# A change to a kernel

A Trainium2 kernel in raw Bass. Each change is traced through the code before it is run; then its result is given, and at the end why.

## The inputs

From the reference program:

~~~python
kernel_name = 'mk_vit_tower_postln_d1_tok_img1024_r4_a9d4b1'
~~~

The reference program's inputs, by name, type and shape:

~~~text
x: float32 [64, 3, 96, 96]
L0_tok_g1: float32 [768]
L0_tok_b1: float32 [768]
L0_tok_W_mlp: float32 [768, 256]
L0_tok_b_mlp: float32 [256]
L0_tok_g2: float32 [256]
L0_tok_b2: float32 [256]
L0_attn_w_qkv: float32 [256, 768]
L0_attn_w_o: float32 [256, 256]
L0_attn_log_xi: float32 [16]
L0_ffn_gate_w: float32 [64, 256]
L0_ffn_gate_bias: float32 [64]
L0_ffn_eg_w: float32 [64, 128, 256]
L0_ffn_eu_w: float32 [64, 128, 256]
L0_ffn_ed_w: float32 [64, 256, 128]
L0_ffn_sg_w: float32 [256, 256]
L0_ffn_su_w: float32 [256, 256]
L0_ffn_sd_w: float32 [256, 256]
~~~

## The kernel

This version passes the check below. Parts that the changes do not touch are left out, as marked.

~~~python
from contextlib import ExitStack
import concourse.bass as bass
from concourse import mybir
F32 = mybir.dt.float32
U32 = mybir.dt.uint32
I32 = mybir.dt.int32
# ... lines 7 to 12 stand in the diff
TILES = TOK // P
PATCH = 768
PC = PATCH // P
D = 256
DC = D // P
HEADS, DH = 16, 16
HALF = HEADS // 2
CI = 8
CHUNKS = IMAGES // CI
CT = CI * SEQ
PAIRS = CI // 2
QP = 64 + SEQ
TRI = 3
GROUPS = -(-HEADS // TRI)
VW = DH + 1
EXPERTS, INTER = 64, 128
NGROUP, TOPG, TOPK = 8, 4, 6
SHARED = 256
TOK_EPS = -1e-05
LN_EPS = 1e-05
MASKED = -1e30
# ... lines 34 to 42 stand in the diff
for _name, _w in (("ident", P), ("k_heads", HALF), ("v_heads", HEADS), ("cos", SEQ), ("sin", SEQ),
                  ("causal", SEQ), ("dist", SEQ), ("decays", HEADS), ("experts", EXPERTS), ("groups", NGROUP),
                  ("before", P), ("ones", P), ("region", EXPERTS), ("tile", 2), ("pad_row", ROW)):
# ... lines 46 to 51 stand in the diff
        return
# ... lines 53 to 61 stand in the diff
            slot = (s - l) % slots
            visit = base + (s - l - slot) // slots
            if first and visit < 0 or last and visit * slots + slot >= tiles:
                continue
            step(visit * slots + slot, visit, slot)
# ... lines 67 to 72 stand in the diff
        at(s, 0, False, True)
def program(nc, patches, w_tok, rows, b1_col, g1_col, w_q, w_k, w_qs, w_ks, w_v, w_o, gate_w, log_xi,
            w_shared, d_shared, w_moe, consts, out):
    h_dram = nc.dram_tensor("h_rows", (TOK, D), F32).ap()
    v_dram = nc.dram_tensor("v_rows", (TOK, D), F32).ap()
    a_dram = nc.dram_tensor("attended_rows", (TOK, D), F32).ap()
    sent = nc.dram_tensor("dispatched_rows", (SPARE + P, ROW), F32).ap()
    sums = [nc.dram_tensor(f"sum{k}", (TOK + P, D), F32).ap() for k in range(SUMS)]
    table_dram = nc.dram_tensor("tile_table", (2 * P, T_COLS), I32).ap()
    with ExitStack() as ctx:
        def sb(name, shape, dt=F32):
            return ctx.enter_context(nc.sbuf_tensor(name, shape, dt))
        def sem(name):
            return ctx.enter_context(nc.semaphore(name))
        banks = [ctx.enter_context(nc.psum_tensor(f"bank{i}", [P, 512], F32)) for i in range(8)]
        cst = sb("cst", [P, CONST_W])
        k_of = {n: cst[:, a:a + w] for n, (a, w) in CONST_AT.items()}
        ident = k_of["ident"]
        wt = sb("wt", [P, PC, D])
        wtg = sb("wtg", [P, PC, D])
# ... lines 93 to 95 left out
        tok_bias = sb("tok_bias", [P, D])
        g2b, b2b = brow[:, D:2 * D], brow[:, 2 * D:3 * D]
        gate_b = brow[:, 3 * D:]
        wq, wk, wqs, wks = sb("wq", [P, DC, D]), sb("wk", [P, DC, D]), sb("wqs", [P, DC, P]), sb("wks", [P, DC, P])
        wv, wo = sb("wv", [P, DC, D]), sb("wo", [P, DC, D])
# ... lines 101 to 105 left out
        minus_half = sb("minus_half", [P, 1])
        hT = sb("hT", [P, DC, TOK])
        big = ctx.enter_context(ExitStack())
# ... lines 109 to 151 stand in the diff
        pT = sb("pT", [P, GROUPS, P])
        si = sb("si", [P, 2, HEADS])
# ... lines 154 to 157 left out
        h2Ts = sb("h2Ts", [P, 2, DC, P])
# ... lines 159 to 161 left out
        gm = sb("gm", [P, 2, 2, NGROUP])
        gi = sb("gi", [P, 2, NGROUP], U32)
        geq = sb("geq", [P, 2, TOPG, NGROUP])
        t8 = sb("t8", [P, 2, 8])
        ti = sb("ti", [P, 2, 8], U32)
        teq = sb("teq", [P, 2, TOPK, EXPERTS])
        tpl = sb("tpl", [P, 2, TOPK, EXPERTS])
        tsum = sb("tsum", [P, 2, 2])
        chosen = sb("chosen", [P, 2, EXPERTS])
        place = sb("place", [P, 2, EXPERTS])
        counts = sb("counts", [P, 2, EXPERTS])
        dest = sb("dest", [P, 2, TOPK])
        desti = sb("desti", [P, 2, TOPK], U32)
# ... lines 175 to 188 stand in the diff
        ids2 = sb("ids2", [P, SUMS], U32)
        sg = sb("sg", [P, 2, INTER])
# ... lines 191 to 209 stand in the diff
            sp.dma_start(cst[:, :], consts).then_inc(S["consts_in"], 16)
            sp.dma_start(g1s[:, :], g1_col).then_inc(S["tok_w_in"], 16)
            sp.dma_start(b1s[:, :], b1_col).then_inc(S["tok_w_in"], 16)
# ... lines 213 to 242 stand in the diff
                        row = (ch * CI + 2 * p + i) * SEQ
                        dst = a_dram[row:row + SEQ, :] if isinstance(ch, int) else a_dram[bass.ds(row, SEQ), :]
                        sp.dma_start(dst, ao[64 * i:64 * i + SEQ, p % 2, :]).then_inc(a_stored[p % 2], 16)
# ... lines 246 to 252 stand in the diff
                wait(sp, S["r_sum"], t - 1)
                sp.dma_start(hi[:, u, :], rows_of(h_dram, t)).then_inc(h_in[u], 16)
            walk(sp, TILES, [(load_c, 0)])
            sp.wait_ge(S["table_set"], 1)
            sp.dma_start(table_dram.rearrange("(b p) c -> p b c", p=P), tvi[:, :, :]).then_inc(S["table_out"], 16)
            sp.wait_ge(S["table_out"], 16)
            sp.dma_start(table[:, :], table_dram.rearrange("(a n) c -> a (n c)", a=1)).then_inc(S["table_in"], 16)
            sp.wait_ge(S["table_in"], 16)
# ... lines 261 to 284 stand in the diff
                wait(sp, S["f_sum"], t - 1)
                for k in range(SUMS):
                    sp.dma_start(si4[:, u, k, :], rows_of(sums[k], t)).then_inc(sums_in[u], 16)
# ... lines 288 to 294 left out
        def _(pool):
            pool.memset(minus_half[:, :], -0.5).then_inc(S["half_set"], 1)
            pool.memset(pr[:, :, :], 0.0).then_inc(S["p_zero"], 1)
            pool.memset(zeros[:, :], 0.0).then_inc(S["zeros_set"], 1)
            pool.memset(counts[:, 0, :], 0.0).then_inc(S["counts_start"], 1)
            pool.iota(ids[:, :], [[P, TILES]], base=0, channel_multiplier=1).then_inc(S["ids_made"], 1)
            pool.wait_ge(S["half_set"], 1)
# ... lines 302 to 320 stand in the diff
                        vbd[0:TRI * SEQ, i, :, 0:DH], vrep[0:TRI * SEQ, i, :].rearrange("p (h d) -> p h d", h=HEADS),
                        v_mask.rearrange("p (h a) -> p h a", a=1).to_broadcast([TRI * SEQ, HEADS, DH]), ALU.mult)
                last.then_inc(S["v_masked"], 1)
                for p in range(PAIRS):
                    n = ch * PAIRS + p + 1
                    pool.wait_ge(S["maxed"], n)
                    pool.tensor_tensor(sc[0:QP, p % 2, :, :], sc[0:QP, p % 2, :, :],
                                       mx[0:QP, p % 2, :].rearrange("p (h a) -> p h a", a=1).to_broadcast([QP, HEADS, SEQ]),
                                       ALU.subtract).then_inc(S["shifted"], 1)
            chunk_loop(pool, chunk)
            def keep_h2T(t, n, u):
# ... lines 332 to 340 stand in the diff
                settled(pool, S["pool_settled"])
                i = ids[:, t:t + 1] if isinstance(t, int) else ids[:, bass.ds(t, 1)]
                pool.tensor_copy(dsp[:, u, :, D + 1].bitcast(U32), i.to_broadcast([P, TOPK])).then_inc(S["id_set"], 1)
            def send(t, n, u):
                pool.wait_ge(S["rows_ready"], t + 1)
                pool.wait_ge(S["h2_copied"], t + 1)
                pool.wait_ge(S["id_set"], t + 1)
# ... lines 348 to 352 left out
            def meta_out(n, v, u):
                pool.wait_ge(rows_in[u], 16 * (v + 1))
                wait(pool, S["y_ready"], n - SUMS + 1)
                settled(pool, S["pool_settled"])
                pool.tensor_copy(meta[:, u, :], xe[:, u, D:ROW]).then_inc(S["meta"], 1)
            def add_y(n, v, u):
                pool.wait_ge(S["y_ready"], n + 1)
                wait(pool, y_added[u], 16 * v)
# ... lines 361 to 367 stand in the diff
                pool.tensor_tensor(si4[:, u, 2, :], si4[:, u, 2, :], si4[:, u, 3, :], ALU.add).then_inc(S["f_pool"], 1)
            walk(pool, TILES, [(f_pool, 0), (power("f_var", "f_rstd", ve, rs), 0)])
        @block.scalar
        def _(act):
            act.wait_ge(S["small_in"], 32)
            act.activation(xi[:, :], xi[:, :], ACT.Exp).then_inc(S["xi_exp"], 1)
            def x_out(t, n, u):
# ... lines 375 to 394 stand in the diff
                act.wait_ge(S["qk_mm"], ch + 1)
                wait(act, S["scores_mm"], ch * PAIRS)
                for h in range(HALF):
                    last = act.activation(kexp[:, 1, h, :], banks[7][:, 0:CT], ACT.Copy, scale=k_of["k_heads"][:, h:h + 1])
                act.activation(qT[:, 1, :], banks[6][:, 0:CT], ACT.Copy).then_inc(S["q_out"], 1)
                act.wait_ge(S["k_rot"], ch + 1)
# ... lines 401 to 467 left out
        def _(dve):
# ... lines 469 to 474 left out
            dve.tensor_tensor(tok_bias[:, :], banks[7][:, 0:D], brow[:, 0:D], ALU.add).then_inc(S["tok_bias_ready"], 1)
            dve.wait_ge(S["tok_bias_ready"], 1)
# ... lines 477 to 480 left out
            dve.tensor_tensor(xi[:, :], xi[:, :], k_of["decays"], ALU.mult).then_inc(S["xi_rec"], 1)
            dve.wait_ge(S["xi_rec"], 2)
            for h in range(HEADS):
# ... lines 484 to 517 stand in the diff
                return ap.rearrange("p (i k) -> p i k", i=CI)
            def chunk(ch):
                dve.wait_ge(S["qk_mm"], ch + 1)
                wait(dve, S["kexp_out"], ch)
                wait(dve, S["scores_mm"], ch * PAIRS)
                for n, (b, table, s) in enumerate(((2, "cos", "k_mul"), (3, "sin", "k_mul"), (0, "cos", "q_mul"), (1, "sin", "q_mul"))):
                    dve.tensor_tensor(images(tmp[:, n, :]), images(banks[b][:, 0:CT]), per_image(k_of[table]), ALU.mult).then_inc(S[s], 1)
                dve.wait_ge(S["k_mul"], 2 * ch + 2)
                dve.tensor_tensor(krot[:, :], tmp[:, 0, :], tmp[:, 1, :], ALU.add).then_inc(S["k_rot"], 1)
                dve.wait_ge(S["q_mul"], 2 * ch + 2)
                dve.tensor_tensor(qT[:, 0, :], tmp[:, 2, :], tmp[:, 3, :], ALU.add).then_inc(S["q_rot"], 1)
# ... lines 529 to 564 left out
            def r_norm(t, n, u):
                dve.wait_ge(S["wo_mm"], t + 1)
# ... lines 567 to 611 stand in the diff
                dve.wait_ge(S["top_eq"], t + 1)
                wait(dve, S["ranked"], t - 1)
                dve.tensor_reduce(chosen[:, u, :], teq[:, u, :, :].rearrange("p j g -> p g j"), AX.X, ALU.add).then_inc(S["chosen"], 1)
            dve.wait_ge(S["counts_start"], 1)
            def places(t, n, u):
                dve.wait_ge(S["ranked"], t + 1)
                dve.tensor_tensor(place[:, u, :], banks[4 + u][:, 0:EXPERTS], counts[:, u, :], ALU.add).then_inc(S["place"], 1)
                dve.tensor_tensor(counts[:, 1 - u, :], banks[4 + u][:, EXPERTS:2 * EXPERTS], counts[:, u, :], ALU.add).then_inc(S["counted"], 1)
# ... lines 620 to 633 left out
            step = [0]
# ... lines 635 to 638 left out
            cnt, tiles, until, start, some, begin = counts[:, 0, :], tb[:, 0, :], tb[:, 1, :], tb[:, 2, :], tb[:, 3, :], tb[:, 4, :]
            part = [tb[:, 5 + k, :] for k in range(4)]
            then(dve.tensor_tensor(begin, cnt, k_of["region"], ALU.add))
            then(dve.tensor_copy(ends[:, :], begin[0:1, :]))
            dve.sem_inc(S["ends_out"], 1)
# ... lines 644 to 672 left out
            dve.sem_inc(S["table_set"], 1)
            dve.wait_ge(S["kept_h2"], TILES)
            for b in range(BLOCKS):
                for m in range(SHARED // P):
# ... lines 677 to 679 left out
                    dve.tensor_tensor(sha[:, m, 1, :], sha[:, m, 0, :], banks[2 * m + 1][:, 0:3 * P], ALU.mult).then_inc(S["sh_act"], 1)
                dve.wait_ge(S["sh_down_mm"], b + 1)
                for c in range(3):
# ... lines 683 to 688 stand in the diff
                dve.tensor_tensor(ae[:, u % 2, :], sg[:, u % 2, :], banks[2 + u % 2][:, INTER:2 * INTER], ALU.mult).then_inc(S["act_ready"], 1)
            def y_out(n, v, u):
                dve.wait_ge(S["down_mm"], n + 1)
# ... lines 692 to 694 left out
                dve.tensor_scalar(ye[:, u, :], banks[6 + u % 2][:, 0:D], meta[:, u, 0:1], None, ALU.mult).then_inc(S["y_ready"], 1)
            walk(dve, E_TILES, [(act_out, 1), (y_out, 3)], SUMS)
            dve.wait_ge(S["sh_added"], BLOCKS)
            def f_norm(t, n, u):
                dve.wait_ge(sums_in[u], 16 * SUMS * (n + 1))
                dve.tensor_tensor(si4[:, u, 0, :], si4[:, u, 0, :], si4[:, u, 1, :], ALU.add).then_inc(S["f_pairs"], 1)
                dve.wait_ge(S["f_pairs"], t + 1)
                dve.tensor_tensor(hl[:, u, :], at(acc, t), si4[:, u, 0, :], ALU.add).then_inc(S["f_first"], 1)
                dve.wait_ge(S["f_first"], t + 1)
# ... lines 704 to 710 stand in the diff
            walk(dve, TILES, [(f_norm, 0)])
        @block.tensor
        def _(pe):
            pe.wait_ge(S["tok_w_in"], 48)
            for c in range(PC):
                last = pe.matmul(banks[7][:, 0:D], b1s[:, c:c + 1].to_broadcast([P, P]), wt[:, c, :], start=(c == 0), stop=(c == PC - 1))
# ... lines 717 to 724 stand in the diff
                for c in range(PC):
                    last = pe.transpose(banks[c // 3][:, (c % 3) * P:(c % 3 + 1) * P], xs[:, u, c * P:(c + 1) * P], ident)
                last.then_inc(S["x_turned"], 1)
            def tok(t, n, u):
# ... lines 729 to 754 stand in the diff
                wait(pe, S["biased"], ch * PAIRS)
# ... lines 756 to 760 left out
                last.then_inc(S["qk_mm"], 1)
                pe.wait_ge(S["q_rot"], ch + 1)
# ... lines 763 to 862 left out
                        shared_down(b - 1)
# ... lines 864 to 887 stand in the diff
                last.then_inc(S["up_mm"], 1)
            def turn_act(n, v, u):
                pe.wait_ge(S["act_ready"], n + 1)
                wait(pe, S["actT_out"], n - 1)
                pe.transpose(banks[4 + u % 2][:, 0:P], ae[:, u % 2, :], ident).then_inc(S["act_turned"], 1)
# ... lines 893 to 900 stand in the diff
    def put(name, value):
        a, w = CONST_AT[name]
        c[:, a:a + w] = value
# ... lines 904 to 929 left out
def kernel(**inputs):
# ... lines 931 to 937 left out
    b, ch, hh, ww = x.shape
# ... lines 939 to 945 left out
    up = np.concatenate([eg, eu], axis=2).reshape(EXPERTS, DC, P, 2 * INTER).transpose(0, 2, 1, 3).reshape(EXPERTS, P, 2 * D)
# ... lines 947 to 965 left out
~~~

## The check

Each version is built for the chip and then run in the instruction-level simulator with its race detector on. The run must end, and the outputs must be finite and agree with the reference within bounds. A version can fail by a data race, a semaphore race, a deadlock, NaN or inf, wrong values, a read of memory that it has not written, or a refusal by the build. The simulator fills memory that was never written with NaN and refuses most reads of bytes that still belong to an earlier tile.

## Change 1, to the kernel above

~~~diff
--- before.py
+++ after.py
@@ -7,6 +7,7 @@
 ALU = mybir.AluOpType
 ACT = mybir.ActivationFunctionType
 AX = mybir.AxisListType
+ENG = mybir.EngineType
 P = 128
 IMAGES, SEQ = 64, 36
 TOK = IMAGES * SEQ
@@ -34,9 +35,10 @@
 ROW = D + 2
 CAP = TOK + P
 SPARE = EXPERTS * CAP
+A_SLOTS = 4
 SUMS = 4
 E_TILES = -(-((TOK * TOPK + EXPERTS * (P - 1)) // P) // SUMS) * SUMS
-W_SLOTS = 4
+W_SLOTS = 8
 T_OFF, T_EXPERT, T_SLOT, T_LOAD, T_COLS = 0, 1, 2, 3, 4
 CONST_AT = {}
 _n = 0
@@ -46,6 +48,7 @@
     CONST_AT[_name] = (_n, _w)
     _n += _w
 CONST_W = _n
+SHARED_W = 2 * HALF * CT + CI * D + CI * HEADS * VW + 4 * CT
 HEAD_ORDER = [h for h in range(HEADS) if h >> 1 & 1] + [h for h in range(HEADS) if not h >> 1 & 1]
 def wait(eng, sem, value):
     if isinstance(value, int) and value <= 0:
@@ -53,9 +56,16 @@
     eng.wait_ge(sem, value)
 def settled(eng, sem):
     eng.sem_inc(sem, 1)
-def walk(eng, tiles, steps, slots=2):
+CLAMPED = "the table's last step clamps every column to its range"
+def entries(nc, engine, row):
+    _, (off, expert, slot, load) = nc.values_load_multi_w_load_instructions(
+        row, engines=(engine,), min_val=0, max_val=SPARE, skip_runtime_bounds_check_because=CLAMPED)
+    def most(value, top):
+        return nc.s_assert_within(value, 0, top, skip_runtime_bounds_check_because=CLAMPED)
+    return off, most(expert, EXPERTS - 1), most(slot, W_SLOTS - 1), most(load, 1)
+def walk(eng, tiles, steps, slots=2, peel=0, begin=None):
     lag = max(l for _, l in steps)
-    head = slots * -(-(slots + lag) // slots)
+    head = max(peel, slots * -(-(slots + lag) // slots))
     loops = (tiles - head) // slots
     def at(s, base, first, last):
         for step, l in steps:
@@ -67,6 +77,8 @@
     for s in range(head):
         at(s, 0, True, False)
     with eng.Fori(head // slots, head // slots + loops) as visit:
+        if begin:
+            begin(visit)
         for s in range(slots):
             at(s, visit, False, False)
     for s in range(head + slots * loops, tiles + lag):
@@ -109,43 +121,53 @@
         names = ("steps_settled pool_settled pe_settled sp_settled consts_in weights_in tok_w_in small_in late_in "
                  "half_set wtg_ready bias_mm tok_bias_ready xi_exp xi_rec bias_set "
                  "x_stats x_var x_rstd x_normed x_turned xT_out tok_mm "
-                 "h_sum h_stats h_var h_rstd h_normed h_scaled h_ready h_turned hT_out hT_kept v_mm v_out "
-                 "qk_mm k_mul q_mul k_rot q_rot kexp_out q_out v_masked v_ones p_zero "
+                 "h_sum h_stats h_var h_rstd h_normed h_scaled h_ready h_turned hT_out v_mm v_out "
+                 "qk_mm k_mul q_mul k_rot q_rot kexp_out q_out v_masked p_zero "
                  "scores_mm biased maxed shifted exped p_turned pT_act pT_dve pv_mm sum_inv attended "
                  "a_turned aT_out wo_mm r_sum r_stats r_var r_rstd h2_ready h2_turned h2T_out h2T_kept "
-                 "gate_mm gate_sig score group_max group_top group_idx group_eq group_mask "
-                 "masked top top_idx top_eq top_sum top_inv top_w h2_copied id_set chosen ranked place "
+                 "gate_mm gate_sig score route_steps "
+                 "top_eq top_inv h2_copied id_set chosen ranked place "
                  "place_part place_sum rows_ready counted counts_start zeros_set ids_made kept_h2 "
-                 "tab table_set table_out table_in ends_out pads_out sums_zeroed "
+                 "tab slots_set table_set table_out table_in ends_out pads_out sums_zeroed "
                  "sh_up_mm sh_silu sh_act sh_down_mm sh_added "
                  "x_turned_e xT_out_e meta up_mm silu act_ready act_turned actT_out down_mm y_ready "
                  "f_pairs f_first f_pool f_sum f_stats f_var f_rstd f_ready").split()
         S = {n: sem(n) for n in names}
-        x_in, h_stored, v_stored = ([sem(f"{n}{u}") for u in range(2)] for n in ("x_in", "h_stored", "v_stored"))
+        x_in, h_stored, v_stored = ([sem(f"{n}{u}") for u in range(A_SLOTS)] for n in ("x_in", "h_stored", "v_stored"))
         vrep_in, a_stored = sem("vrep_in"), [sem(f"a_stored{u}") for u in range(2)]
         a_in, h_in, o_stored, sums_in = ([sem(f"{n}{u}") for u in range(2)] for n in ("a_in", "h_in", "o_stored", "sums_in"))
         rows_sent = [sem(f"rows_sent{u}") for u in range(2)]
         w_in, rows_in, y_added = ([sem(f"{n}{u}") for u in range(SUMS)] for n in ("w_in", "rows_in", "y_added"))
-        xs = sb("xs", [P, 2, PATCH])
-        xT = sb("xT", [P, 2, PC, P])
+        hl = sb("hl", [P, 2, D])
+        st2 = sb("st2", [P, 2, 6])
+        mv2 = sb("mv2", [P, 2, 2])
+        ve = sb("ve", [P, 2, 1])
+        rs = sb("rs", [P, 2, 1])
         st = sb("st", [P, 2, 2, 6])
         mv = sb("mv", [P, 2, 2])
-        ve = sb("ve", [P, 2, 1])
-        rs = sb("rs", [P, 2, 1])
-        st2 = sb("st2", [P, 2, 6])
-        mv2 = sb("mv2", [P, 2, 2])
         ve2 = sb("ve2", [P, 2, 1])
         rs2 = sb("rs2", [P, 2, 1])
-        hl = sb("hl", [P, 2, D])
-        hs = sb("hs", [P, 2, D])
-        hTs = sb("hTs", [P, 2, DC, P])
-        vs = sb("vs", [P, 2, D])
-        tmp = sb("tmp", [P, 4, CT])
         qT = sb("qT", [P, 2, CT])
         krot = sb("krot", [P, CT])
-        kexp = sb("kexp", [P, 2, HALF, CT])
-        vrep = sb("vrep", [P, CI, D])
-        vbd = sb("vbd", [P, CI, HEADS, VW])
+        shared = sb("shared", [P, SHARED_W])
+        def carve(start, shape, letters):
+            size = 1
+            for n in shape:
+                size *= n
+            flat = shared[:, start:start + size]
+            names = letters.split()
+            return flat.rearrange(f"p ({letters}) -> p {letters}", **dict(zip(names[1:], shape[1:]))), start + size
+        xs, _n = carve(0, [A_SLOTS, PATCH], "u n")
+        xT, _n = carve(_n, [2, PC, P], "u c n")
+        hs, _n = carve(_n, [A_SLOTS, D], "u n")
+        vs, _n = carve(_n, [A_SLOTS, D], "u n")
+        hTs, _n = carve(_n, [2, DC, P], "u c n")
+        assert _n <= SHARED_W
+        kexp, _n = carve(0, [2, HALF, CT], "a h t")
+        vrep, _n = carve(_n, [CI, D], "i d")
+        vbd, _n = carve(_n, [CI, HEADS, VW], "i h w")
+        tmp, _n = carve(_n, [4, CT], "n t")
+        assert _n <= SHARED_W
         sc = sb("sc", [P, 2, HEADS, SEQ])
         mx = sb("mx", [P, 2, HEADS])
         pr = sb("pr", [P, 2, HEADS * SEQ])
@@ -175,14 +197,15 @@
         ids = sb("ids", [P, TILES], U32)
         zeros = sb("zeros", [P, D])
         acc = sb("acc", [P, TILES, D])
-        sha = xs[:, :, :].rearrange("p m (a n) -> p m a n", a=2)
+        sha, _n = carve(0, [SHARED // P, 2, 3 * P], "m a n")
         tb = sb("tb", [P, 9, EXPERTS])
         tbi = sb("tbi", [P, EXPERTS], I32)
         tv = sb("tv", [P, 2, 8])
         tvi = sb("tvi", [P, 2, T_COLS], I32)
         ends = sb("ends", [1, EXPERTS], I32)
         table = sb("table", [1, 2 * P * T_COLS], I32)
-        moe = kexp[:, :, :, :].rearrange("p a h t -> p (a h t)")[:, 0:W_SLOTS * 3 * D].rearrange("p (w n) -> p w n", w=W_SLOTS)
+        slot_row = sb("slot_row", [1, 2 * P], I32)
+        moe, _n = carve(0, [W_SLOTS, 3 * D], "w n")
         xe = sb("xe", [P, SUMS, ROW])
         xeT = sb("xeT", [P, 2, DC, P])
         meta = sb("meta", [P, SUMS, 2])
@@ -191,19 +214,23 @@
         ae = sb("ae", [P, 2, INTER])
         aeT = sb("aeT", [P, 2, P])
         ye = sb("ye", [P, SUMS, D])
-        si4 = vrep[:, :, :].rearrange("p (u k) d -> p u k d", u=2)
+        si4, _n = carve(0, [2, SUMS, D], "u k d")
         of = sb("of", [P, 2, D])
         block = ctx.enter_context(nc.Block())
         def rows_of(dram, t):
             return dram[bass.ds(t * P, P), :] if not isinstance(t, int) else dram[t * P:(t + 1) * P, :]
-        def cols(ap, c, t):
-            return ap[:, c, bass.ds(t * P, P)] if not isinstance(t, int) else ap[:, c, t * P:(t + 1) * P]
+        def cols_of(ap, t):
+            return ap[:, :, bass.ds(t * P, P)] if not isinstance(t, int) else ap[:, :, t * P:(t + 1) * P]
         def at(ap, t):
             return ap[:, bass.ds(t, 1), :].rearrange("p a b -> p (a b)") if not isinstance(t, int) else ap[:, t, :]
+        def in_slot(u):
+            return (TILES - u + A_SLOTS - 1) // A_SLOTS
         def chunk_loop(eng, body):
             body(0)
             with eng.Fori(1, CHUNKS) as ch:
                 body(ch)
+        def table_row(n):
+            return table[0:1, n * T_COLS:(n + 1) * T_COLS] if isinstance(n, int) else table[0:1, bass.ds(n * T_COLS, T_COLS)]
         BLOCKS = TILES // 3
         @block.sync
         def _(sp):
@@ -213,30 +240,34 @@
             sp.dma_start(wt[:, :, :], w_tok).then_inc(S["tok_w_in"], 16)
             sp.dma_start(brow[:, :], rows.to_broadcast([P, 3 * D + EXPERTS])).then_inc(S["small_in"], 16)
             sp.dma_start(xi[:, :], log_xi.to_broadcast([P, HEADS])).then_inc(S["small_in"], 16)
-            sp.wait_ge(S["zeros_set"], 1)
-            for k in range(SUMS):
-                sp.dma_start(sums[k].rearrange("(t p) d -> p t d", p=P),
-                             zeros[:, :].rearrange("p (a d) -> p a d", a=1).to_broadcast([P, (TOK + P) // P, D])).then_inc(S["sums_zeroed"], 16)
             def load_x(t, n, u):
-                wait(sp, S["x_turned"], t - 1)
+                wait(sp, S["x_turned"], t - A_SLOTS + 1)
                 sp.dma_start(xs[:, u, :], rows_of(patches, t)).then_inc(x_in[u], 16)
                 if isinstance(t, int) and t == 1:
                     for dst, src in ((wv, w_v), (wq, w_q), (wk, w_k), (wqs, w_qs), (wks, w_ks)):
                         sp.dma_start(dst[:, :, :], src).then_inc(S["weights_in"], 16)
+                if isinstance(t, int) and t == A_SLOTS:
                     for dst, src in ((wo, w_o), (gw, gate_w), (wsh, w_shared), (dsh, d_shared)):
                         sp.dma_start(dst[:, :, :], src).then_inc(S["late_in"], 16)
             def store_h(t, n, u):
                 sp.wait_ge(S["h_ready"], t + 1)
                 sp.dma_start(rows_of(h_dram, t), hs[:, u, :]).then_inc(h_stored[u], 16)
-            walk(sp, TILES, [(load_x, 0), (store_h, 1)])
-            for u in range(2):
-                sp.wait_ge(v_stored[u], 16 * (TILES // 2))
+            walk(sp, TILES, [(load_x, 0), (store_h, 3)], A_SLOTS)
+            for u in range(A_SLOTS):
+                sp.wait_ge(v_stored[u], 16 * in_slot(u))
+                sp.wait_ge(h_stored[u], 16 * in_slot(u))
+            sp.wait_ge(S["zeros_set"], 1)
             def chunk(ch):
                 wait(sp, S["v_masked"], ch)
                 src = (v_dram[ch * CT:(ch + 1) * CT, :] if isinstance(ch, int) else v_dram[bass.ds(ch * CT, CT), :])
                 for c in range(TRI):
                     sp.dma_start(vrep[c * SEQ:(c + 1) * SEQ, :, :],
                                  src.rearrange("(i k) d -> k i d", k=SEQ)).then_inc(vrep_in, 16)
+                part = (TOK + P) // CHUNKS
+                for k in range(SUMS):
+                    dst = sums[k][ch * part:(ch + 1) * part, :] if isinstance(ch, int) else sums[k][bass.ds(ch * part, part), :]
+                    sp.dma_start(dst.rearrange("(t p) d -> p t d", t=4),
+                                 zeros[0:part // 4, :].rearrange("p (a d) -> p a d", a=1).to_broadcast([part // 4, 4, D])).then_inc(S["sums_zeroed"], 16)
                 for p in range(PAIRS):
                     sp.wait_ge(S["attended"], ch * PAIRS + p + 1)
                     for i in range(2):
@@ -246,7 +277,6 @@
             chunk_loop(sp, chunk)
             for u in range(2):
                 sp.wait_ge(a_stored[u], 16 * 2 * CHUNKS * PAIRS // 2)
-                sp.wait_ge(h_stored[u], 16 * (TILES // 2))
             def load_c(t, n, u):
                 wait(sp, S["a_turned"], t - 1)
                 sp.dma_start(ai[:, u, :], rows_of(a_dram, t)).then_inc(a_in[u], 16)
@@ -261,24 +291,20 @@
             for u in range(2):
                 sp.wait_ge(rows_sent[u], 16 * TOPK * (TILES // 2))
             sp.wait_ge(S["pads_out"], 16 * (EXPERTS + 1))
-            sp.wait_ge(S["sums_zeroed"], 16 * SUMS)
+            sp.wait_ge(S["sums_zeroed"], 16 * SUMS * CHUNKS)
             def load_e(n, v, u):
-                def entry(col, most):
-                    where = table[0:1, n * T_COLS + col:n * T_COLS + col + 1] if isinstance(n, int) else table[0:1, bass.ds(n * T_COLS + col, 1)]
-                    return sp.value_load(where, min_val=0, max_val=most)
-                off, expert, slot, load = entry(T_OFF, SPARE), entry(T_EXPERT, EXPERTS - 1), entry(T_SLOT, W_SLOTS - 1), entry(T_LOAD, 1)
+                off, expert, slot, load = entries(nc, ENG.SP, table_row(n))
                 wait(sp, S["meta"], n - SUMS + 1)
                 wait(sp, S["x_turned_e"], n - SUMS + 1)
                 settled(sp, S["sp_settled"])
                 sp.dma_start(xe[:, u, :], sent[bass.ds(off, P), :]).then_inc(rows_in[u], 16)
                 wait(sp, S["down_mm"], n - W_SLOTS + 1)
                 settled(sp, S["sp_settled"])
-                if not isinstance(n, int) or n >= W_SLOTS:
-                    sp.wait_ge(w_in[(u + 3) % 4], 16 * v if u == 0 else 16 * (v + 1))
+                wait(sp, w_in[u], 16 * v)
                 settled(sp, S["sp_settled"])
                 sp.dma_start(moe[:, bass.ds(slot, 1), :].rearrange("p a n -> p (a n)"),
                              w_moe[bass.ds(expert, 1), :, :].rearrange("a p n -> (a p) n"), cond=load).then_inc(w_in[u], 16)
-            walk(sp, E_TILES, [(load_e, 0)], SUMS)
+            walk(sp, E_TILES, [(load_e, 0)], SUMS, peel=W_SLOTS)
             for k in range(SUMS):
                 sp.wait_ge(y_added[k], 16 * (E_TILES // SUMS))
             def load_sums(t, n, u):
@@ -302,19 +328,24 @@
             def power(name_in, name_out, src, dst):
                 def step(t, n, u):
                     pool.wait_ge(S[name_in], t + 1)
-                    pool.tensor_tensor(dst[:, u, :], src[:, u, :], minus_half[:, :], ALU.pow).then_inc(S[name_out], 1)
+                    pool.tensor_tensor(dst[:, u % 2, :], src[:, u % 2, :], minus_half[:, :], ALU.pow).then_inc(S[name_out], 1)
                 return step
-            def keep_hT(t, n, u):
-                pool.wait_ge(S["hT_out"], t + 1)
-                for c in range(DC):
-                    last = pool.tensor_copy(cols(hT, c, t), hTs[:, u, c, :])
-                last.then_inc(S["hT_kept"], 1)
-            walk(pool, TILES, [(power("x_var", "x_rstd", ve, rs), 0), (power("h_var", "h_rstd", ve2, rs2), 1), (keep_hT, 2)])
+            pool.wait_ge(S["small_in"], 32)
+            def h_affine(t, n, u):
+                pool.wait_ge(S["h_normed"], t + 1)
+                wait(pool, h_stored[u], 16 * n)
+                wait(pool, S["h_turned"], t - A_SLOTS + 1)
+                settled(pool, S["pool_settled"])
+                pool.tensor_tensor(hs[:, u, :], hl[:, u % 2, :], g2b, ALU.mult).then_inc(S["h_scaled"], 1)
+                pool.wait_ge(S["h_scaled"], t + 1)
+                pool.tensor_tensor(hs[:, u, :], hs[:, u, :], b2b, ALU.add).then_inc(S["h_ready"], 1)
+            walk(pool, TILES, [(power("x_var", "x_rstd", ve, rs), 0), (power("h_var", "h_rstd", ve2, rs2), 2), (h_affine, 2)], A_SLOTS)
             v_mask = k_of["v_heads"][0:TRI * SEQ, :]
             pool.wait_ge(S["consts_in"], 16)
-            pool.tensor_copy(vbd[0:TRI * SEQ, :, :, DH], v_mask.rearrange("p (a h) -> p a h", a=1).to_broadcast([TRI * SEQ, CI, HEADS])).then_inc(S["v_ones"], 1)
             def chunk(ch):
                 pool.wait_ge(vrep_in, 16 * TRI * (ch + 1))
+                if isinstance(ch, int):
+                    pool.tensor_copy(vbd[0:TRI * SEQ, :, :, DH], v_mask.rearrange("p (a h) -> p a h", a=1).to_broadcast([TRI * SEQ, CI, HEADS]))
                 wait(pool, S["pv_mm"], ch * PAIRS)
                 for i in range(CI):
                     last = pool.tensor_tensor(
@@ -332,9 +363,7 @@
                 pool.wait_ge(S["h2T_out"], t + 1)
                 if isinstance(t, int) and t == 0:
                     pool.wait_ge(S["qk_mm"], CHUNKS)
-                for c in range(DC):
-                    last = pool.tensor_copy(cols(hT, c, t), h2Ts[:, u, c, :])
-                last.then_inc(S["h2T_kept"], 1)
+                pool.tensor_copy(cols_of(hT, t), h2Ts[:, u, :, :]).then_inc(S["h2T_kept"], 1)
             pool.wait_ge(S["ids_made"], 1)
             def number(t, n, u):
                 wait(pool, rows_sent[u], 16 * TOPK * n)
@@ -361,7 +390,7 @@
                 settled(pool, S["pool_settled"])
                 pool.indirect_dma_start(sums[u], bass.IndirectOffsetOnAxis(ap=ids2[:, u:u + 1], axis=0),
                                         ye[:, u, :], None, compute_op=ALU.add).then_inc(y_added[u], 16)
-            pool.wait_ge(S["sums_zeroed"], 16 * SUMS)
+            pool.wait_ge(S["sums_zeroed"], 16 * SUMS * CHUNKS)
             walk(pool, E_TILES, [(meta_out, 0), (add_y, 3)], SUMS)
             def f_pool(t, n, u):
                 pool.wait_ge(sums_in[u], 16 * SUMS * (n + 1))
@@ -375,20 +404,21 @@
                 act.wait_ge(S["x_turned"], t + 1)
                 wait(act, S["tok_mm"], t - 1)
                 for c in range(2):
-                    last = act.activation(xT[:, u, 3 * c:3 * c + 3, :], banks[c][:, 0:3 * P], ACT.Copy)
+                    last = act.activation(xT[:, u % 2, 3 * c:3 * c + 3, :], banks[c][:, 0:3 * P], ACT.Copy)
                 last.then_inc(S["xT_out"], 1)
             def hT_out(t, n, u):
                 act.wait_ge(S["h_turned"], t + 1)
                 wait(act, S["v_mm"], t - 1)
-                wait(act, S["hT_kept"], t - 1)
-                act.activation(hTs[:, u, :, :], banks[4 + u][:, 0:D], ACT.Copy).then_inc(S["hT_out"], 1)
+                turned = banks[4 + u % 2][:, 0:D].rearrange("p (c k) -> p c k", c=DC)
+                act.activation(hTs[:, u % 2, :, :], turned, ACT.Copy)
+                act.activation(cols_of(hT, t), turned, ACT.Copy).then_inc(S["hT_out"], 1)
             def v_out(t, n, u):
                 act.wait_ge(S["v_mm"], t + 1)
                 wait(act, v_stored[u], 16 * n)
-                act.activation(vs[:, u, :], banks[6 + u][:, 0:D], ACT.Copy).then_inc(S["v_out"], 1)
+                act.activation(vs[:, u, :], banks[6 + u % 2][:, 0:D], ACT.Copy).then_inc(S["v_out"], 1)
                 act.wait_ge(S["v_out"], t + 1)
                 act.dma_start(rows_of(v_dram, t), vs[:, u, :]).then_inc(v_stored[u], 16)
-            walk(act, TILES, [(x_out, 0), (hT_out, 2), (v_out, 2)])
+            walk(act, TILES, [(hT_out, 3), (v_out, 4), (x_out, 0)], A_SLOTS)
             act.wait_ge(S["consts_in"], 16)
             act.wait_ge(S["p_zero"], 1)
             def chunk(ch):
@@ -484,34 +514,40 @@
                 last = dve.scalar_tensor_tensor(out=bias[:, h, :], in0=k_of["dist"], scalar=xi[:, h:h + 1],
                                                 in1=k_of["causal"], op0=ALU.mult, op1=ALU.add)
             last.then_inc(S["bias_set"], 1)
-            def norm_stats(t, u, srcs, stats, mean_var, var_eps, eps, s_stats, s_var):
-                for k, src in enumerate(srcs):
-                    last = dve.bn_stats(stats[:, k, :] if len(srcs) > 1 else stats, src)
-                last.then_inc(S[s_stats], 1)
-                dve.wait_ge(S[s_stats], 2 * t + 1)
-                settled(dve, S["steps_settled"])
-                dve.bn_aggr(mean_var[:, u, :], stats.rearrange("p a b -> p (a b)") if len(srcs) > 1 else stats).then_inc(S[s_stats], 1)
-                dve.wait_ge(S[s_stats], 2 * t + 2)
-                dve.tensor_scalar(var_eps[:, u, :], mean_var[:, u, 1:2], eps, None, ALU.add).then_inc(S[s_var], 1)
+            def norm_steps(srcs, stats, mean_var, var_eps, eps, s_stats, s_var):
+                def bn(t, n, u):
+                    parts = srcs(u)
+                    for k, src in enumerate(parts):
+                        last = dve.bn_stats(stats[:, u % 2, k, :] if len(parts) > 1 else stats[:, u % 2, :], src)
+                    last.then_inc(S[s_stats], 1)
+                def aggregate(t, n, u):
+                    dve.wait_ge(S[s_stats], 2 * t + 1)
+                    settled(dve, S["steps_settled"])
+                    both = stats[:, u % 2]
+                    dve.bn_aggr(mean_var[:, u % 2, :], both.rearrange("p a b -> p (a b)") if len(both.shape) > 2 else both).then_inc(S[s_stats], 1)
+                def add_eps(t, n, u):
+                    dve.wait_ge(S[s_stats], 2 * t + 2)
+                    dve.tensor_scalar(var_eps[:, u % 2, :], mean_var[:, u % 2, 1:2], eps, None, ALU.add).then_inc(S[s_var], 1)
+                return bn, aggregate, add_eps
+            x_bn, x_aggr, x_eps = norm_steps(lambda u: [xs[:, u, 0:PATCH // 2], xs[:, u, PATCH // 2:]], st, mv, ve, TOK_EPS, "x_stats", "x_var")
+            h_bn, h_aggr, h_eps = norm_steps(lambda u: [hl[:, u % 2, :]], st2, mv2, ve2, TOK_EPS, "h_stats", "h_var")
+            def x_start(t, n, u):
+                dve.wait_ge(x_in[u], 16 * (n + 1))
+                x_bn(t, n, u)
             def x_norm(t, n, u):
-                dve.wait_ge(x_in[u], 16 * (n + 1))
-                norm_stats(t, u, [xs[:, u, 0:PATCH // 2], xs[:, u, PATCH // 2:]], st[:, u, :, :], mv, ve, TOK_EPS, "x_stats", "x_var")
                 dve.wait_ge(S["x_rstd"], t + 1)
-                dve.tensor_scalar(xs[:, u, :], xs[:, u, :], mv[:, u, 0:1], rs[:, u, :], ALU.subtract, ALU.mult).then_inc(S["x_normed"], 1)
+                dve.tensor_scalar(xs[:, u, :], xs[:, u, :], mv[:, u % 2, 0:1], rs[:, u % 2, :], ALU.subtract, ALU.mult).then_inc(S["x_normed"], 1)
+            def h_sum(t, n, u):
+                dve.wait_ge(S["tok_mm"], t + 1)
+                wait(dve, S["h_scaled"], t - 1)
+                dve.tensor_tensor(hl[:, u % 2, :], banks[2 + u % 2][:, 0:D], tok_bias[:, :], ALU.add).then_inc(S["h_sum"], 1)
+            def h_start(t, n, u):
+                dve.wait_ge(S["h_sum"], t + 1)
+                h_bn(t, n, u)
             def h_norm(t, n, u):
-                dve.wait_ge(S["tok_mm"], t + 1)
-                dve.tensor_tensor(hl[:, u, :], banks[2 + u][:, 0:D], tok_bias[:, :], ALU.add).then_inc(S["h_sum"], 1)
-                dve.wait_ge(S["h_sum"], t + 1)
-                norm_stats(t, u, [hl[:, u, :]], st2[:, u, :], mv2, ve2, TOK_EPS, "h_stats", "h_var")
                 dve.wait_ge(S["h_rstd"], t + 1)
-                dve.tensor_scalar(hl[:, u, :], hl[:, u, :], mv2[:, u, 0:1], rs2[:, u, :], ALU.subtract, ALU.mult).then_inc(S["h_normed"], 1)
-                dve.wait_ge(S["h_normed"], t + 1)
-                dve.tensor_tensor(hl[:, u, :], hl[:, u, :], g2b, ALU.mult).then_inc(S["h_scaled"], 1)
-                dve.wait_ge(S["h_scaled"], t + 1)
-                wait(dve, h_stored[u], 16 * n)
-                wait(dve, S["h_turned"], t - 1)
-                dve.tensor_tensor(hs[:, u, :], hl[:, u, :], b2b, ALU.add).then_inc(S["h_ready"], 1)
-            walk(dve, TILES, [(x_norm, 0), (h_norm, 1)])
+                dve.tensor_scalar(hl[:, u % 2, :], hl[:, u % 2, :], mv2[:, u % 2, 0:1], rs2[:, u % 2, :], ALU.subtract, ALU.mult).then_inc(S["h_normed"], 1)
+            walk(dve, TILES, [(x_start, 0), (h_sum, 2), (x_aggr, 0), (h_start, 2), (x_eps, 0), (h_aggr, 2), (h_eps, 2), (x_norm, 0), (h_norm, 2)], A_SLOTS)
             def per_image(ap):
                 return ap.rearrange("p (a k) -> p a k", a=1).to_broadcast([P, CI, SEQ])
             def images(ap):
@@ -567,45 +603,49 @@
                 dve.wait_ge(h_in[u], 16 * (n + 1))
                 dve.tensor_tensor(hl[:, u, :], banks[1][:, 0:D], hi[:, u, :], ALU.add).then_inc(S["r_sum"], 1)
                 dve.wait_ge(S["r_sum"], t + 1)
-                norm_stats(t, u, [hl[:, u, :]], st2[:, u, :], mv2, ve, LN_EPS, "r_stats", "r_var")
+                for step in norm_steps(lambda u: [hl[:, u, :]], st2, mv2, ve, LN_EPS, "r_stats", "r_var"):
+                    step(t, n, u)
                 dve.wait_ge(S["r_rstd"], t + 1)
                 wait(dve, S["h2_turned"], t - 1)
                 wait(dve, S["kept_h2"], t - 1)
                 dve.tensor_scalar(h2[:, u, :], hl[:, u, :], mv2[:, u, 0:1], rs[:, u, :], ALU.subtract, ALU.mult).then_inc(S["h2_ready"], 1)
+            route_steps = "group_max group_top group_idx group_eq group_mask masked top top_idx top_sum".split()
+            def after(step, t):
+                dve.wait_ge(S["route_steps"], len(route_steps) * t + route_steps.index(step) + 1)
             def route(t, n, u):
                 r = rt[:, u, :, :]
                 dve.wait_ge(S["gate_sig"], t + 1)
                 dve.tensor_tensor(r[:, 1, :], r[:, 0, :], gate_b, ALU.add).then_inc(S["score"], 1)
                 dve.wait_ge(S["score"], t + 1)
-                dve.tensor_reduce(gm[:, u, 0, :], r[:, 1, :].rearrange("p (g e) -> p g e", g=NGROUP), AX.X, ALU.max).then_inc(S["group_max"], 1)
-                dve.wait_ge(S["group_max"], t + 1)
+                dve.tensor_reduce(gm[:, u, 0, :], r[:, 1, :].rearrange("p (g e) -> p g e", g=NGROUP), AX.X, ALU.max).then_inc(S["route_steps"], 1)
+                after("group_max", t)
                 settled(dve, S["steps_settled"])
-                dve.max(gm[:, u, 1, :], gm[:, u, 0, :]).then_inc(S["group_top"], 1)
-                dve.wait_ge(S["group_top"], t + 1)
+                dve.max(gm[:, u, 1, :], gm[:, u, 0, :]).then_inc(S["route_steps"], 1)
+                after("group_top", t)
                 settled(dve, S["steps_settled"])
-                dve.max_index(gi[:, u, :], gm[:, u, 1, :], gm[:, u, 0, :]).then_inc(S["group_idx"], 1)
-                dve.wait_ge(S["group_idx"], t + 1)
+                dve.max_index(gi[:, u, :], gm[:, u, 1, :], gm[:, u, 0, :]).then_inc(S["route_steps"], 1)
+                after("group_idx", t)
                 dve.tensor_tensor(geq[:, u, :, :], gi[:, u, 0:TOPG].rearrange("p (j a) -> p j a", a=1).to_broadcast([P, TOPG, NGROUP]),
                                   k_of["groups"].rearrange("p (a g) -> p a g", a=1).to_broadcast([P, TOPG, NGROUP]),
-                                  ALU.is_equal).then_inc(S["group_eq"], 1)
-                dve.wait_ge(S["group_eq"], t + 1)
-                dve.tensor_reduce(gm[:, u, 0, :], geq[:, u, :, :].rearrange("p j g -> p g j"), AX.X, ALU.add).then_inc(S["group_mask"], 1)
-                dve.wait_ge(S["group_mask"], t + 1)
+                                  ALU.is_equal).then_inc(S["route_steps"], 1)
+                after("group_eq", t)
+                dve.tensor_reduce(gm[:, u, 0, :], geq[:, u, :, :].rearrange("p j g -> p g j"), AX.X, ALU.add).then_inc(S["route_steps"], 1)
+                after("group_mask", t)
                 dve.tensor_tensor(r[:, 2, :].rearrange("p (g e) -> p g e", g=NGROUP), r[:, 1, :].rearrange("p (g e) -> p g e", g=NGROUP),
                                   gm[:, u, 0, :].rearrange("p (g a) -> p g a", a=1).to_broadcast([P, NGROUP, EXPERTS // NGROUP]),
-                                  ALU.mult).then_inc(S["masked"], 1)
-                dve.wait_ge(S["masked"], t + 1)
+                                  ALU.mult).then_inc(S["route_steps"], 1)
+                after("masked", t)
                 settled(dve, S["steps_settled"])
-                dve.max(t8[:, u, :], r[:, 2, :]).then_inc(S["top"], 1)
-                dve.wait_ge(S["top"], t + 1)
+                dve.max(t8[:, u, :], r[:, 2, :]).then_inc(S["route_steps"], 1)
+                after("top", t)
                 settled(dve, S["steps_settled"])
-                dve.max_index(ti[:, u, :], t8[:, u, :], r[:, 2, :]).then_inc(S["top_idx"], 1)
-                dve.tensor_reduce(tsum[:, u, 0:1], t8[:, u, 0:TOPK], AX.X, ALU.add).then_inc(S["top_sum"], 1)
-                dve.wait_ge(S["top_sum"], t + 1)
+                dve.max_index(ti[:, u, :], t8[:, u, :], r[:, 2, :]).then_inc(S["route_steps"], 1)
+                dve.tensor_reduce(tsum[:, u, 0:1], t8[:, u, 0:TOPK], AX.X, ALU.add).then_inc(S["route_steps"], 1)
+                after("top_sum", t)
                 dve.tensor_scalar(tsum[:, u, 1:2], tsum[:, u, 0:1], 1e-8, None, ALU.add).then_inc(S["top_inv"], 1)
                 dve.wait_ge(S["top_inv"], 2 * t + 1)
                 dve.reciprocal(tsum[:, u, 0:1], tsum[:, u, 1:2]).then_inc(S["top_inv"], 1)
-                dve.wait_ge(S["top_idx"], t + 1)
+                after("top_idx", t)
                 dve.tensor_tensor(teq[:, u, :, :], ti[:, u, 0:TOPK].rearrange("p (j a) -> p j a", a=1).to_broadcast([P, TOPK, EXPERTS]),
                                   k_of["experts"].rearrange("p (a g) -> p a g", a=1).to_broadcast([P, TOPK, EXPERTS]),
                                   ALU.is_equal).then_inc(S["top_eq"], 1)
@@ -683,6 +723,8 @@
                     tile = 3 * b + c
                     last = dve.tensor_tensor(acc[:, tile, :], banks[4 + 2 * (b % 2) + c // 2][:, (c % 2) * D:(c % 2 + 1) * D], acc[:, tile, :], ALU.add)
                 last.then_inc(S["sh_added"], 1)
+            dve.wait_ge(S["table_in"], 16)
+            dve.tensor_copy(slot_row[:, :], table[:, :].rearrange("a (n c) -> a n c", c=T_COLS)[:, :, T_SLOT]).then_inc(S["slots_set"], 1)
             def act_out(n, v, u):
                 dve.wait_ge(S["silu"], n + 1)
                 wait(dve, S["act_turned"], n - 1)
@@ -704,7 +746,8 @@
                 dve.wait_ge(S["f_pool"], t + 1)
                 dve.tensor_tensor(hl[:, u, :], hl[:, u, :], si4[:, u, 2, :], ALU.add).then_inc(S["f_sum"], 1)
                 dve.wait_ge(S["f_sum"], t + 1)
-                norm_stats(t, u, [hl[:, u, :]], st2[:, u, :], mv2, ve, LN_EPS, "f_stats", "f_var")
+                for step in norm_steps(lambda u: [hl[:, u, :]], st2, mv2, ve, LN_EPS, "f_stats", "f_var"):
+                    step(t, n, u)
                 dve.wait_ge(S["f_rstd"], t + 1)
                 wait(dve, o_stored[u], 16 * n)
                 dve.tensor_scalar(of[:, u, :], hl[:, u, :], mv2[:, u, 0:1], rs[:, u, :], ALU.subtract, ALU.mult).then_inc(S["f_ready"], 1)
@@ -717,8 +760,6 @@
             last.then_inc(S["bias_mm"], 1)
             pe.wait_ge(S["wtg_ready"], 1)
             pe.wait_ge(S["consts_in"], 16)
-            pe.wait_ge(S["weights_in"], 16 * 5)
-            pe.wait_ge(S["tok_bias_ready"], 1)
             def turn_x(t, n, u):
                 pe.wait_ge(S["x_normed"], t + 1)
                 wait(pe, S["xT_out"], t)
@@ -729,26 +770,28 @@
                 pe.wait_ge(S["xT_out"], t + 1)
                 wait(pe, S["h_sum"], t - 1)
                 for c in range(PC):
-                    last = pe.matmul(banks[2 + u][:, 0:D], xT[:, u, c, :], wtg[:, c, :], start=(c == 0), stop=(c == PC - 1))
+                    last = pe.matmul(banks[2 + u % 2][:, 0:D], xT[:, u % 2, c, :], wtg[:, c, :], start=(c == 0), stop=(c == PC - 1))
                 last.then_inc(S["tok_mm"], 1)
             def turn_h(t, n, u):
                 pe.wait_ge(S["h_ready"], t + 1)
                 wait(pe, S["hT_out"], t - 1)
                 for c in range(DC):
-                    last = pe.transpose(banks[4 + u][:, c * P:(c + 1) * P], hs[:, u, c * P:(c + 1) * P], ident)
+                    last = pe.transpose(banks[4 + u % 2][:, c * P:(c + 1) * P], hs[:, u, c * P:(c + 1) * P], ident)
                 last.then_inc(S["h_turned"], 1)
             def values(t, n, u):
                 pe.wait_ge(S["hT_out"], t + 1)
                 wait(pe, S["v_out"], t - 1)
+                if isinstance(t, int) and t == 0:
+                    pe.wait_ge(S["weights_in"], 16 * 5)
+                    pe.wait_ge(S["tok_bias_ready"], 1)
                 for c in range(DC):
-                    last = pe.matmul(banks[6 + u][:, 0:D], hTs[:, u, c, :], wv[:, c, :], start=(c == 0), stop=(c == DC - 1))
+                    last = pe.matmul(banks[6 + u % 2][:, 0:D], hTs[:, u % 2, c, :], wv[:, c, :], start=(c == 0), stop=(c == DC - 1))
                 last.then_inc(S["v_mm"], 1)
-            walk(pe, TILES, [(turn_x, 0), (turn_h, 2), (tok, 1), (values, 2)])
-            pe.wait_ge(S["hT_kept"], TILES)
+            walk(pe, TILES, [(turn_h, 3), (values, 4), (turn_x, 0), (tok, 1)], A_SLOTS)
+            pe.wait_ge(S["hT_out"], TILES)
             pe.wait_ge(S["v_out"], TILES)
             pe.wait_ge(S["h_sum"], TILES)
             pe.wait_ge(S["xT_out"], TILES)
-            pe.wait_ge(S["v_ones"], 1)
             def chunk(ch):
                 def tokens(c):
                     return hT[:, c, ch * CT:(ch + 1) * CT] if isinstance(ch, int) else hT[:, c, bass.ds(ch * CT, CT)]
@@ -864,24 +907,32 @@
             shared_down(BLOCKS - 1)
             pe.wait_ge(S["sh_act"], 2 * BLOCKS)
             pe.wait_ge(S["sh_added"], BLOCKS)
-            pe.wait_ge(S["table_in"], 16)
+            pe.wait_ge(S["slots_set"], 1)
             def turn_xe(n, v, u):
                 pe.wait_ge(rows_in[u], 16 * (v + 1))
                 wait(pe, S["xT_out_e"], n - 1)
                 for c in range(DC):
                     last = pe.transpose(banks[u % 2][:, c * P:(c + 1) * P], xe[:, u, c * P:(c + 1) * P], ident)
                 last.then_inc(S["x_turned_e"], 1)
-            def weights(n, cols):
-                where = (table[0:1, n * T_COLS + T_SLOT:n * T_COLS + T_SLOT + 1] if isinstance(n, int)
-                         else table[0:1, bass.ds(n * T_COLS + T_SLOT, 1)])
+            of_tiles = {}
+            def load_slots(v):
                 settled(pe, S["pe_settled"])
-                slot = pe.value_load(where, min_val=0, max_val=W_SLOTS - 1)
+                _, slots = nc.values_load_multi_w_load_instructions(
+                    slot_row[0:1, bass.ds((v - 1) * SUMS, 2 * SUMS)], engines=(ENG.PE,), min_val=0, max_val=W_SLOTS - 1,
+                    skip_runtime_bounds_check_because=CLAMPED)
+                of_tiles.update({k - SUMS: slot for k, slot in enumerate(slots)})
+            def weights(n, place, cols):
+                if isinstance(n, int):
+                    _, (slot,) = nc.values_load_multi_w_load_instructions(
+                        slot_row[0:1, n:n + 1], engines=(ENG.PE,), min_val=0, max_val=W_SLOTS - 1, skip_runtime_bounds_check_because=CLAMPED)
+                else:
+                    slot = of_tiles[place]
                 return moe[:, bass.ds(slot, 1), cols].rearrange("p a n -> p (a n)")
             def up(n, v, u):
                 pe.wait_ge(S["xT_out_e"], n + 1)
                 pe.wait_ge(w_in[u], 16 * (v + 1))
                 wait(pe, S["act_ready"], n - 1)
-                w = weights(n, slice(0, 2 * D))
+                w = weights(n, u if u < SUMS - 1 else -1, slice(0, 2 * D))
                 for c in range(DC):
                     last = pe.matmul(banks[2 + u % 2][:, 0:2 * INTER], xeT[:, u % 2, c, :], w[:, c * 2 * INTER:(c + 1) * 2 * INTER],
                                      start=(c == 0), stop=(c == DC - 1))
@@ -893,8 +944,8 @@
             def down(n, v, u):
                 pe.wait_ge(S["actT_out"], n + 1)
                 wait(pe, S["y_ready"], n - 1)
-                pe.matmul(banks[6 + u % 2][:, 0:D], aeT[:, u % 2, :], weights(n, slice(2 * D, 3 * D)), start=True, stop=True).then_inc(S["down_mm"], 1)
-            walk(pe, E_TILES, [(up, 1), (turn_act, 2), (turn_xe, 0), (down, 3)], SUMS)
+                pe.matmul(banks[6 + u % 2][:, 0:D], aeT[:, u % 2, :], weights(n, u - SUMS if u else 0, slice(2 * D, 3 * D)), start=True, stop=True).then_inc(S["down_mm"], 1)
+            walk(pe, E_TILES, [(up, 1), (turn_act, 2), (turn_xe, 0), (down, 3)], SUMS, begin=load_slots)
 def shape_constants():
     import numpy as np
     c = np.zeros((P, CONST_W), np.float32)
~~~

### Trace

**1. Hunks in order.**
- `ENG`, `A_SLOTS = 4`, `W_SLOTS` 4 to 8, `SHARED_W`.
- `entries` (table-row loads); `walk` gains `peel` and `begin`.
- Semaphores: `hT_kept`, `v_ones` and the routing names go; `route_steps` and `slots_set` come; `x_in`, `h_stored`, `v_stored` get four each.
- One SBUF tensor `shared`; `xs xT hs vs hTs` carved from it, then `kexp vrep vbd tmp`, then `sha`, `moe`, `si4`, each from offset 0. `slot_row` is new.
- SP: four-slot loads, zeroing of `sums` moved into chunks, new `load_e` waits.
- Pool: `h_affine`, ones of `vbd` in chunk 0, one-copy `keep_h2T`.
- ACT: writes `hT` directly; four slots.
- DVE: split norm steps, `route_steps`, copy into `slot_row`.
- PE: banks by `u % 2`, later weights wait, slots from `slot_row`.

**2. Carved sizes.** CT = 288. `SHARED_W` = 4608 + 2048 + 2176 + 1152 = 9984 floats. The first carve is xs 0..3072, xT ..4608, hs ..5632, vs ..6656, hTs ..7168. The second is kexp 0..4608, vrep ..6656, vbd ..8832, tmp ..9984. Both asserts hold. The replaced tensors summed to 14592 floats, so space shrinks.

**3. Does phase B overwrite phase A bytes still in use?** `kexp` lies on xs and xT. ACT writes it after `qk_mm` 1, and PE issues that after every `tok` and `turn_x`; the Trainium skill, on the TensorE, states that matmuls complete in program order. `vrep` lies on hs and vs; SP waits for `v_stored[u]` and `h_stored[u]` at `16 * in_slot(u)`. TILES = 18 gives 5, 5, 4, 4, which sum to 18. `vbd` lies on hTs, and Pool writes it after `vrep_in`, hence after every `v_stored`, hence after every `values`. Closed by those waits.

**4. Four-slot walk.** DVE has lag 2 and head 8; loops = (18 - 8)//4 = 2, and the tail starts at 16. PE and ACT have lag 4 and head 8; SP lag 3 and head 8. Tile 4 therefore is an int, and the `late_in` loads are issued. `load_x(4)` waits `x_turned` 1, which is tile 0, the last user of slot 0. `h_sum(t)` waits `h_scaled` t-1, so tile t-2 has left `hl[u % 2]`. `h_affine(4)` waits `h_stored[0]` 16 and `h_turned` 1. Each slot is guarded.

**5. Can the new order deadlock?** At step s DVE needs `tok_mm` for tile s-2, which PE gives in step s-1. Before that PE needs `h_ready` for tile s-4, from Pool step s-2, and `hT_out` for tile s-5, from ACT step s-2. ACT step s-2 begins with tile s-5, turned by PE in its step s-2, and only ends with `x_out(s-2)`, which uses PE step s-2. `x_norm(s)` needs Pool step s, behind `h_affine(s-3)`, whose `h_normed` is from DVE step s-1. Every dependency points to an earlier step or an earlier place in the same step. No cycle.

**6. Norm counts.** `bn` and `aggregate` each add 1 to `x_stats`; waits 2t+1 and 2t+2 are exact, and x and h have separate semaphores. `ve[t % 2]` is rewritten after `x_norm(t-2)` has waited for `x_rstd`. Closed.

**7. Zeroing.** `part` = 2432//8 = 304; 304 = 4 × 76; `zeros[0:76]` is legal. Eight chunks cover 2432 rows. The total is 16·4·8 = 512, which SP and Pool wait for in full.

**8. Ones of `vbd`.** Pool writes column DH before the masked products of the same chunk, and `v_masked` comes on a later Pool write. The products only write 0:DH, so the ones survive all chunks. The Trainium skill, on GPSIMD, warns that consecutive Pool instructions are not a barrier between the cores; here no Pool instruction reads the ones across cores, and each core reaches its share of the last product after its share of the copy.

**9. Routing.** There are nine names and nine increments per tile. `top_idx` is position 8 and `top_sum` position 9, in issue order on a strict FIFO engine. `after("top_idx")` wants 9t+8. Closed.

**10. Slots on PE.** `load_slots(v)` reads tiles 4(v-1)..4v+3 under keys -4..3. `up`, lag 1: s=0 gives u=3, tile 4v-1, key -1; s=1 gives key 0. `down`, lag 3: u=1,2,3 use keys -3,-2,-1; u=0 uses key 0, tile 4v. Correct. `slot_row` has 256 entries and E_TILES = 172. It is written after `table_in` 16, and PE waits `slots_set`.

**11. `load_e` reuse.** For n=8 the wait is `down_mm` 1, which frees the tile eight back. `w_in[u]` at `16 * v` makes each increment wait for its predecessor. `peel=W_SLOTS` makes the first eight tiles ints, so early waits drop out. The slot formula is left out.

**12. Does `moe` collide with another carve of its phase?** `moe` is [8, 768] at 0..6144. `si4` at 0..2048 is loaded after all `y_added`, which follow every `down_mm`; closed. `sha` is [2, 2, 384] at 0..1536: exactly `moe` slots 0 and 1. Before the change `sha` lay in `xs` and `moe` in `kexp`, separate tensors.

**13. What orders `sha` against the first `moe` load?** DVE runs `dve.sem_inc(S["table_set"], 1)`, then `dve.wait_ge(S["kept_h2"], TILES)`, and only then the BLOCKS = 6 shared blocks, which write `sha[:, m, 1, :]`. PE's shared-down matmuls follow on `sh_act`. SP, after `table_set`, waits `table_out`, `table_in`, `rows_sent`, `pads_out` and `sums_zeroed`. For n=0 the `meta`, `x_turned_e`, `down_mm` and `w_in` waits all have values at or below 0 and vanish. Then it issues `sp.dma_start(moe[:, bass.ds(slot, 1), :]...)`. No wait of SP names `sh_act`, `sh_down_mm` or `sh_added`.

**14. Could another wait imply it?** `rows_sent` follows routing and `sums_zeroed` attention; neither follows the shared blocks. `table_in` follows `table_set`, which precedes them. `pads_out` is raised in left-out lines; its input `ends_out` is raised before the table is built. Only an issue placed after the final `sh_down_mm` would close the gap, and no printed line shows that. `slots_set` is raised after `sh_added`, but it holds back only PE. The load is thus free to write into `sha`'s bytes while DVE, ACT and PE use `sha`.

**15. Weighing.** Space, order, counts and slot keys hold. The unordered pair is the SP load of `moe` against the uses of `sha` by DVE, ACT and PE in the same bytes. The race detector should report it before any value is compared; the remaining doubt is the unseen place of `pads_out`. The forecast is a data race in SBUF.

Verdict before the run: it fails with a data race (chance of passing: 12 in 100).

### Result

The version failed with a data race.

~~~text
RaceCondition: Single-core race (core 0)
WRITE(shared) without proper synchronization with prior op READ(shared) which is DVE instruction #1019, but this WRITE is only synchronized with DVE instructions through #1014. The current op is SDMA packets on HWDGE queue of SP (qSPDynamicHW) engines 0,1,2,3,4,5,6,7,8,9,10,11,12,13,14,15 (#210 on engine 0).
Prior Instruction I-3464 : DVE TensorTensor wait:S[sh_down_mm]>=5 out=[dt.float32@shared_set+1152:[[9984, 128], [1, 384]]] in=[dt.float32@shared_set+768:[[9984, 128], [1, 384]], dt.float32@bank3_set:[[512, 128], [1, 384]]] op=AluOpType.mult  update:S[sh_act]++1
Current Instruction I-420 :  SP DMACopy out=[dt.float32@shared_set:R[SP_tmp_408][[9984, 128], [1, 768]], R64[SP_bcreg0_lo:SP_bcreg0_hi]] in=[dt.float32@w_moe_set:R[SP_tmp_418][[768, 128], [1, 768]], R64[SP_bcreg0_lo:SP_bcreg0_hi]] queue=qSPDynamicHW mode=Copy oob_is_err=False cce_op=AluOpType.bypass single_packet=False ant_dge_precooked=True  update:S[w_in0]+=16
~~~

## Trying a fix

Step 13 found this fault: SP's `moe` load, I-420 updating `w_in0`, may overwrite `shared` at 1152 while DVE #1019, I-3464, reads `sha` there in its last block; the load is ordered only through #1014. SP needs a wait on `sh_added`.

~~~diff
--- before.py
+++ after.py
@@ -293,4 +293,5 @@
             sp.wait_ge(S["pads_out"], 16 * (EXPERTS + 1))
             sp.wait_ge(S["sums_zeroed"], 16 * SUMS * CHUNKS)
+            sp.wait_ge(S["sh_added"], BLOCKS)
             def load_e(n, v, u):
                 off, expert, slot, load = entries(nc, ENG.SP, table_row(n))
~~~

The sixth `sh_added` comes from DVE after its last `sh_down_mm` wait, so all reads and writes of `sha` precede the first `moe` load. No deadlock should arise: SP completes `table_in` earlier, and the shared blocks likely need nothing from `load_e`. The count is exact and space is unchanged. A second fault in the eight-slot loads or the PE slot registers may have been hidden, so some doubt remains. Chance of passing: 80 in 100.

The patched version passed the check.

The run confirms that waiting for `sh_added` at `BLOCKS` closes the race; the patched version was not run on a chip. The cause puts the DVE read at 1152, but its operand is `in=[dt.float32@shared_set+768`; 1152 is its `out`. The patch orders more than needed: the first `xe` loads and those of `moe` slots outside `sha` lose their overlap with the shared blocks. A wait placed after tile 0's `xe` load would spare that load alone. That the shared blocks need nothing from `load_e` rests on left-out lines; the patched run, which ended, shows no deadlock.

## Why change 1 failed

The deciding rule comes from the code and the message: where buffers are carved from the same bytes, the first write of the later one must be ordered after the last use of the earlier one. The earlier kernel had `sha` in `xs` and `moe` in `kexp`, separate tensors. On a chip, not run, weights or activations could be overwritten, since per the Trainium skill's overview the engines synchronise only through semaphores.

The trace in hindsight. Steps 12 to 14 decided it, and their finding holds: identical bytes for `sha` and slots 0 and 1, and, ahead of the first `moe` load, no printed wait of SP that follows the shared blocks. Recounted: 9984 floats in `SHARED_W`, 14592 replaced, 1536 for `sha`, 172 expert tiles, 512 for `sums_zeroed`, `in_slot` 5, 5, 4, 4. Step 14 is wrong that `slots_set` holds back only PE: PE issues `turn_xe` after it, and from tile 4 on SP waits for `x_turned_e` at `n - SUMS + 1`, so only the loads of tiles 0 to 3 were free to race. Step 14 left the place of `pads_out` open. The result settles that whatever stands there does not cover the last shared product, though something unprinted gives SP a partial order with DVE. Step 11 left the slot formula open, and the message prints only a register for it. The patched version differs from the failing one only in SP's wait for `sh_added`, so the simulator found nothing against the walk order, the counts or the slot keys.

To carry over. When separate buffers are carved from one tensor by phase, compare the byte ranges of buffers whose phases overlap, and check that the first writes of the later phase are ordered after the last reads and writes of the earlier buffer. First trips whose reuse waits drop out, as in this DMA, deserve a look of their own.
